# A change to a kernel

A Trainium2 kernel in raw Bass. Each change is traced through the code before it is run; then its result is given, and at the end why.

## The inputs

The reference program's inputs, by name, type and shape:

~~~text
L0_attn_x: float32 [8, 512, 256]
L0_attn_qkv_w: float32 [768, 256]
L0_attn_qkv_b: float32 [768]
L0_attn_w1w: float32 [64, 256]
L0_attn_w2w: float32 [64, 256]
L0_attn_r1w: float32 [64, 256]
L0_attn_r2w: float32 [64, 256]
L0_attn_memv_w: float32 [256, 256]
L0_attn_memv_b: float32 [256]
L0_attn_memg_w: float32 [16, 256]
L0_attn_memg_b: float32 [16]
L0_attn_mem_scale: float32 [16]
L0_attn_iter_mix: float32 []
L0_attn_out_w: float32 [256, 256]
L0_attn_out_b: float32 [256]
L0_attn_decay_logits: float32 [16]
L0_ffn_w1: float32 [4, 256, 1024]
L0_ffn_b1: float32 [4, 1024]
L0_ffn_w2: float32 [4, 1024, 256]
L0_ffn_b2: float32 [4, 256]
L0_ffn_wr: float32 [256, 4]
L0_ffn_br: float32 [4]
~~~

## The kernel

This version passes the check below. Parts that the changes do not touch are left out, as marked.

~~~python
from contextlib import ExitStack
import numpy as np
import concourse.bass as bass
from concourse import mybir
F32, F16, BF16, I32 = mybir.dt.float32, mybir.dt.float16, mybir.dt.bfloat16, mybir.dt.int32
ACT = mybir.ActivationFunctionType
ALU = mybir.AluOpType
AX = mybir.AxisListType
P = 128
B, T, D, H = 8, 512, 256, 16
DH = D // H
KC = D // P
# ... lines 13 to 15 left out
W_SCALE = 64.0
# ... lines 17 to 24 left out
E, F = 4, 1024
N = B * T
HC = F // P
ROWS = 256
TILES = 2 * N // ROWS + E - 1
# ... lines 30 to 43 stand in the diff
UNITS_STORED = (2, 3, 4, 0, 5, 1, 6, 7)
SCALED_BY = {0: "aaaa", 1: "aaaa", 2: "pppp", 3: "pppp", 4: "ppdp", 5: "ppdp", 6: "aapd", 7: "aapd", 8: "dada"}
CHUNK = 1024
CHUNKS = 4
# ... lines 48 to 72 left out
def stages_of_the_tail():
    tail = {
# ... lines 75 to 90 left out
        (16, 0): [("x1_rows", 2)], (16, 1): [("x1_rows", 3)],
# ... lines 92 to 97 stand in the diff
    def __init__(self, k, a, b):
# ... lines 99 to 106 left out
    def value(self):
        return self.k * self.a + self.b
def value(i):
    return i.value() if isinstance(i, Count) else i
class Counter:
    def __init__(self, eng, apart=False):
        self.eng, self.apart, self.k, self.product, self.sums, self.turn = eng, apart, None, {}, [], 0
    def __call__(self, count):
        if isinstance(count, int):
            return count
        eng = self.eng
# ... lines 118 to 137 left out
def attention_and_ffn(nc, x_tok, x_tr, w_proj, qk_bias, v_bias, mem_bias, gate_bias, mem_scale, iter_mix, decay_logits, w_out,
                      out_bias, w_route, b_route, w_1, b_1, w_2, b_2, out):
    ctx = ExitStack()
    with ctx:
        sb = lambda name, shape, dt: ctx.enter_context(nc.sbuf_tensor(name, shape, dt))
        ps = lambda name: ctx.enter_context(nc.psum_tensor(name, [P, 512], F32))
        sem = lambda name: ctx.enter_context(nc.semaphore(name))
        dram = lambda name, shape, dt: nc.dram_tensor(name, shape, dt, kind="Internal").ap()
# ... lines 146 to 148 left out
        slots = dram("slots", (E * REGION, ROW), F32)
        sums = dram("sums", (N + ROWS, D), F32)
        c_rows = dram("c_rows", (E, D), F32)
        def carve(arena, at, shape, dt):
            size = 4 if dt in (F32, I32) else 2
            n = int(np.prod(shape))
            flat = arena[:, at // 4:at // 4 + n * size // 4]
            flat = flat if dt == F32 else flat.bitcast(dt)
            if len(shape) > 1:
                axes = " ".join(f"a{m}" for m in range(len(shape)))
                flat = flat.rearrange(f"p ({axes}) -> p {axes}", **{f"a{m}": shape[m] for m in range(len(shape))})
            return flat, at + n * size
        arena_a = sb("arena_a", [P, 73728 // 4], F32)
        arena_b = sb("arena_b", [P, 59552 // 4], F32)
# ... lines 163 to 167 left out
        decay_t, at = carve(arena_a, at, (H, 2 * P), F32)
        mv_even, at = carve(arena_a, at, (C, D), F32)
        probs, after_probs = carve(arena_b, 0, (10, T), F32)
        w_stage, _ = carve(arena_b, 0, (KC, COL_END), F32)
        w_hi, at = carve(arena_b, after_probs, (KC, COL_END), F16)
        w_lo, at = carve(arena_b, at, (KC, COL_END), F16)
        x_f, at = carve(arena_b, at, (KC, T), F32)
# ... lines 175 to 178 left out
        qk_parts, at = carve(arena_b, at, (4, 2, T), F16)
        before_v_aug = at
        v_aug, at = carve(arena_b, at, (C, H, 32), F32)
        w_ffn, _ = carve(arena_a, 0, (E * CHUNKS * 2 * CHUNK,), F16)
        w_by_expert = w_ffn.rearrange("p (e w) -> p e w", e=E)
        w_raw, _ = carve(arena_a, 2 * 4 * CHUNK, (E * CHUNKS, CHUNK), F32)
        raw_chunks = lambda n, m=1: w_raw[:, n:n + m, :]
        g_hi, g_lo, xt_hi, xt_lo, rows_x, y_out = ([None, None] for _ in range(6))
        at = 0
# ... lines 188 to 190 left out
        g_32, at = carve(arena_b, at, (4, ROWS), F32)
        assert at <= after_probs
        at = after_probs
# ... lines 194 to 198 left out
        base, at = carve(arena_b, at, (E, D), F32)
        b2_all, at = carve(arena_b, at, (E, D), F32)
        c_sum, at = carve(arena_b, at, (D,), F32)
        tau, at = carve(arena_b, at, (TABLE,), F32)
        over, at = carve(arena_b, at, (TABLE,), F32)
        in_expert, at = carve(arena_b, at, (TABLE,), F32)
        tokens_of, at = carve(arena_b, at, (TABLE,), F32)
        rows_to, at = carve(arena_b, at, (TABLE,), F32)
        wrapped, at = carve(arena_b, at, (TABLE,), F32)
        past, at = carve(arena_b, at, (E - 1, TABLE,), F32)
        b1_now, at = carve(arena_b, at, (2, HC,), F32)
        gate_now, at = carve(arena_b, at, (2, 2,), F32)
        gate_part, at = carve(arena_b, at, (3, 2,), F32)
        token_now, at = carve(arena_b, at, (2, 2,), I32)
        ALL_BLOCKS = BLOCKS + KEPT_BLOCKS
        bst_f, at = carve(arena_b, at, (ALL_BLOCKS, 6), F32)
        mean_var_f, at = carve(arena_b, at, (ALL_BLOCKS, 2), F32)
# ... lines 216 to 234 stand in the diff
        mask_st = sb("mask_st", [P, P], BF16)
        mask_ts = sb("mask_ts", [P, T], F32)
        before = sb("before", [P, P], BF16)
# ... lines 238 to 250 left out
        tab_f = sb("tab_f", [P, 4, TABLE], F32)
        tab_i = sb("tab_i", [P, 3, TABLE], I32)
# ... lines 253 to 261 left out
        tile_no = sb("tile_no", [P, TABLE], F32)
        lane = sb("lane", [P, C], F32)
# ... lines 264 to 288 left out
        rows_kept = res_of[0]
# ... lines 290 to 325 left out
        place = sb("place", [P, C, E], F32)
# ... lines 327 to 336 left out
        n_tiles = sb("n_tiles", [P, E], F32)
        count = sb("count", [P, E], F32)
        more = sb("more", [P, E], F32)
        less_tiles = sb("less_tiles", [P, E], F32)
        last_tile = sb("last_tile", [P, 1], F32)
        st_ps = [ps(f"st{n}") for n in range(2)]
        sm_ps = [ps(f"sm{n}") for n in range(3)]
        pv_ps = ps("pv")
        y_ps = [pv_ps, sm_ps[2]]
        ms_ps = [ps(f"ms{n}") for n in range(2)]
# ... lines 347 to 378 left out
        rows_x_in = [sem(f"rows_x_in{n}") for n in range(2)]
        xt_ready, xt_hi_s, xt_lo_s, row_info, u_ready, gelu_done, ghi_done, hid_done = map(sem, (
            "xt_ready", "xt_hi_s", "xt_lo_s", "row_info", "u_ready", "gelu_done", "ghi_done", "hid_done"))
        y_ready, y_read, yg_done, added, b1_set, f_chain = map(sem, ("y_ready", "y_read", "yg_done", "added", "b1_set", "f_chain"))
# ... lines 383 to 387 left out
        kept_chain, kept_set, kept_rows_ready, same_done, kept_moved, kept_y_ready, kept_sum = map(sem, (
            "kept_chain", "kept_set", "kept_rows_ready", "same_done", "kept_moved", "kept_y_ready", "kept_sum"))
# ... lines 390 to 393 left out
        block = ctx.enter_context(nc.Block())
# ... lines 395 to 415 left out
        def tail(mine, t, point):
            for stage, n in tail_stages.get((t, point), ()) if isinstance(t, int) else ():
                if stage in mine:
                    mine[stage](n)
        def ffn_schedule(eng, tile, before_late):
            for t in range(UNROLLED):
                tile(t, t % 2, True, t > 0)
            before_late()
            with eng.Fori(0, (FIRST_KEPT - UNROLLED) // 2) as k:
                tile(Count(k, 2, UNROLLED), UNROLLED % 2, True, True)
                tile(Count(k, 2, UNROLLED + 1), 1 - UNROLLED % 2, True, True)
            for t in range(FIRST_KEPT, TILES):
                tile(t, t % 2, True, True)
            tile(TILES, TILES % 2, False, True)
        def place_of(n):
            return (n + C - 1) % C
        def blocks_for(engine, g):
            return [n for n in range(*GROUPS[g]) if SCALED_BY[n // UNIT][n % UNIT] == engine[0]]
        def done_by(engine, blocks):
            order = [n for g in range(len(GROUPS)) for n in blocks_for(engine, g)]
# ... lines 436 to 442 stand in the diff
            return (st_ps[0], st_ps[1], sm_ps[0], sm_ps[1])[hc % 4]
        maxima_blocks = (((0, 3, 0),), ((1, 3, 0),), ((0, 2, 0), (0, 0, 3 * P)), ((1, 2, 0), (1, 0, 3 * P)), ((0, 1, 0), (1, 1, 2 * P)))
        def later(i, n):
# ... lines 446 to 451 stand in the diff
        def _(sp):
            n_of = Counter(sp, apart=True)
            bc = lambda a, n: bass.AP(tensor=a.tensor, offset=0, ap=[[0, P], [1, n]])
            sp.dma_start(h_tmp[:, 0:1], decay_logits).then_inc(small_in, 16)
            sp.dma_start(alpha[:, 0:1], bc(iter_mix, 1)).then_inc(small_in, 16)
            def load_x(b):
                sp.dma_start(x_f[:, :, :], x_tr[:, bass.ds(value(b), 1), :, :].rearrange("p o k t -> p (o k) t")).then_inc(x_in, 16)
# ... lines 459 to 492 left out
            def rows_to_dram(a):
# ... lines 494 to 496 left out
                for m in range(4):
                    sp.wait_ge(qk_lo, n_of(4 * a + m + 1))
                    rows, order = ((q_rows, (1, 0)), (k_rows, (0, 1)))[m // 2]
# ... lines 500 to 510 left out
            def rows_from_dram(a, par, m):
# ... lines 512 to 518 left out
                for p in range(2):
# ... lines 520 to 522 left out
                    sp.dma_start(q[48:49, js], q_rows[p, 32:33, js]).then_inc(rows_in[m], 16)
# ... lines 524 to 531 stand in the diff
                    sp.wait_ge(order_done, 1)
                    for p in range(E):
                        expert_at.append(sp.value_load(order_i[0:1, p:p + 1], min_val=0, max_val=E - 1))
# ... lines 535 to 593 left out
            def tile(t, par, up, down):
                if up:
                    sp.wait_ge(xt_ready, n_of(t + 1))
                    sp.wait_ge(row_info, n_of(t + 1))
# ... lines 598 to 604 stand in the diff
                sp.wait_ge(scattered, 128 * B)
# ... lines 606 to 610 left out
            for n in range(2):
                sp.wait_ge(rows_x_in[n], 16 * ((TILES + 1 - n) // 2))
            sums_by_block = sums[0:N, :].rearrange("(c p) d -> p c d", p=P)
            out_by_block = out[0:N, :].rearrange("(c p) d -> p c d", p=P)
            sp.wait_ge(added, 32 * FIRST_KEPT)
            for n in (1, 0, 2, 3, 4):
                first, home = homes[n]
                sp.dma_start(home, sums_by_block[:, first:first + home.shape[1], :]).then_inc(fin_in[n], 16)
            for u in UNITS_STORED:
# ... lines 620 to 622 left out
                        sp.wait_ge(scaled, done_by(engine, blocks))
# ... lines 624 to 629 stand in the diff
            pool.memset(ident[:, :], 0.0).then_inc(pool_chain, 1)
# ... lines 631 to 635 left out
            def split_x(b, par):
                pool.wait_ge(xhi_done, n_of(b + 1))
                pool.tensor_tensor(x_lo[par][:, :, 2:], x_f[:, :, :], x_hi[par][:, :, 2:], ALU.subtract).then_inc(xlo_done, 1)
# ... lines 639 to 779 left out
            def tile(t, par, up, down):
                if down and not kept(t - 1):
                    for m in range(2):
                        pool.wait_ge(yg_done, n_of(2 * (t - 1) + m + 1))
                        if m == 0 and later(t, 2):
                            pool.wait_ge(added, n_of(32 * (t - 1)))
                        n_of.stand(t)
                        pool.indirect_dma_start(sums, bass.IndirectOffsetOnAxis(ap=token_now[:, 1 - par, m:m + 1], axis=0),
                                                y_out[1 - par][:, m, :], None, compute_op=ALU.add).then_inc(added, 16)
# ... lines 789 to 794 left out
# ... lines 795 to 832 stand in the diff
# ... lines 833 to 836 left out
            def split_x(a, par):
                act.wait_ge(x_in, n_of(16 * a + 16))
                act.activation(x_hi[par][:, :, 2:], x_f[:, :, :], ACT.Copy).then_inc(xhi_done, 1)
# ... lines 840 to 842 left out
            def weights(n):
# ... lines 844 to 847 left out
                act.activation(w_ffn[:, 2 * CHUNK * n:2 * CHUNK * n + CHUNK], raw_chunks(n)[:, 0, :], ACT.Copy, scale=W_SCALE).then_inc(whi_done, 1)
            def queries(a, m):
# ... lines 850 to 852 left out
                act.activation(qk_parts[:, m, 0, :], ms_ps[m % 2][:, :], ACT.Identity, bias=qk_b[:, m:m + 1]).then_inc(qk_hi, 1)
            def rows_high(t, par):
# ... lines 855 to 861 stand in the diff
# ... lines 862 to 964 left out
            act.activation(gb[:, :], b1_all[:, :, :].rearrange("p e c -> p (e c)"), ACT.Gelu).then_inc(gb_done, 1)
# ... lines 966 to 968 left out
            act.activation(gelu_warm[:, :], gb[:, 0:1], ACT.Gelu)
# ... lines 970 to 984 stand in the diff
# ... lines 985 to 987 left out
            def sums_of(g):
                first, end = GROUPS[g]
# ... lines 990 to 992 left out
                act.wait_ge(square_done, end - first)
                act.activation(sum_f[:, 0, first:end], sum_f[:, 0, first:end], ACT.Copy, scale=-1.0 / D).then_inc(square_done, 1)
            def squares_of(g):
                first, end = GROUPS[g]
# ... lines 997 to 999 left out
            def seed(g):
                first, end = GROUPS[g]
# ... lines 1002 to 1022 left out
        def _(pe):
# ... lines 1024 to 1032 left out
            def rows_of(t, par):
                if not later(t, 1):
                    pe.wait_ge(cs_read, 6 * B - 1)
                pe.wait_ge(rows_x_in[par], n_of(16 * half(t) + 16))
# ... lines 1037 to 1044 stand in the diff
                    reader = [(qk_lo, 4 * i + 3), (qk_lo, 4 * i + 4)]
# ... lines 1046 to 1204 left out
                def expert_of_nothing(_):
# ... lines 1206 to 1208 left out
                    for hc in range(HC):
                        for e in range(E):
                            rows = w2_raw[2 * e + hc // 4][:, hc % 4 // 2, D * (hc % 2):D * (hc % 2) + D]
# ... lines 1212 to 1228 left out
            for kc in range(KC):
                last = pe.matmul(pv_ps[:, 0:D], v_b[:, kc:kc + 1].broadcast_to([P, P]), w_o[:, kc, :], start=kc == 0, stop=kc == KC - 1)
            last.then_inc(bias_ready, 1)
            pe.wait_ge(w_hi_done, 2)
            pe.wait_ge(dve_const, 4)
# ... lines 1234 to 1251 stand in the diff
                    if hc >= 4 or later(t, 1):
                        pe.wait_ge(ghi_done, n_of(HC * t + hc - 3))
# ... lines 1254 to 1270 stand in the diff
                                             start=hc == 0 and m == 0 and n == 0, stop=hc == HC - 1 and n == 2, skip_group_check=True)
# ... lines 1272 to 1276 left out
                if up:
                    pe.wait_ge(xt_lo_s, n_of(t + 1))
# ... lines 1279 to 1285 left out
                    up_expert = bass.ds(pe.snap(expert_regs[1], min_val=0, max_val=E - 1), 1)
# ... lines 1287 to 1308 left out
        def _(dve):
# ... lines 1310 to 1362 left out
            def f(ins):
                links[0] += 1
                ins.then_inc(table_chain, 1)
            def f_wait():
                dve.wait_ge(table_chain, links[0])
# ... lines 1368 to 1403 left out
            def tiles_of(out, rows, more_rows):
                f(dve.tensor_scalar(n_tok, rows, more_rows, None, ALU.add))
                f_wait()
                f(dve.tensor_scalar(n_int, n_tok, ROWS.bit_length() - 1, None, ALU.arith_shift_right))
                f_wait()
                f(dve.tensor_copy(out, n_int))
                f_wait()
            def starts_of(tiles):
                f(dve.memset(starts[:, 0:1], 0.0))
                f(dve.tensor_copy(starts[:, 1:2], tiles[:, 0:1]))
                f_wait()
                for e in range(1, E):
                    f(dve.tensor_tensor(starts[:, e + 1:e + 2], starts[:, e:e + 1], tiles[:, e:e + 1], ALU.add))
                    f_wait()
            def by_position(out, n, first, steps):
                f(dve.tensor_scalar(out, past[:, 0, 0:n], steps[:, 0:1], first, ALU.mult, ALU.add))
                f_wait()
                for e in range(1, E - 1):
                    f(dve.scalar_tensor_tensor(out, past[:, e, 0:n], steps[:, e:e + 1], out, ALU.mult, ALU.add))
                    f_wait()
            def positions(at, n, now):
                for e in range(E - 1):
                    f(dve.tensor_scalar(past[:, e, 0:n], now, starts[:, e + 1:e + 2], None, ALU.is_ge))
                f_wait()
                f(dve.tensor_tensor(tab_f[:, 3, at:at + n], past[:, 0, 0:n], past[:, 1, 0:n], ALU.add))
                f_wait()
                f(dve.tensor_tensor(tab_f[:, 3, at:at + n], tab_f[:, 3, at:at + n], past[:, 2, 0:n], ALU.add))
                f_wait()
# ... lines 1432 to 1442 left out
            def early_table(part):
# ... lines 1444 to 1454 left out
                else:
                    f(dve.tensor_tensor(in_expert[:, 0:n], in_expert[:, 0:n], now, ALU.add))
                    f_wait()
                    f(dve.tensor_scalar(tokens_of[:, 0:n], in_expert[:, 0:n], float(ROWS), float(ROWS), ALU.mult, ALU.add))
                    experts(at, n)
                    f(dve.scalar_tensor_tensor(tab_f[:, 1, at:at + n], tab_f[:, 0, at:at + n], float(REGION), tokens_of[:, 0:n], ALU.mult, ALU.add))
                    f_wait()
# ... lines 1462 to 1468 stand in the diff
                    f_wait()
                    f(dve.scalar_tensor_tensor(early, early, 0.0, full, ALU.max, ALU.min))
# ... lines 1471 to 1502 stand in the diff
                    f_wait()
# ... lines 1504 to 1510 stand in the diff
                tl = [0]
# ... lines 1512 to 1722 left out
            def bias_for(t, par):
                if later(t, 2):
                    dve.wait_ge(ghi_done, n_of(HC * (t - 1)))
                dve.tensor_copy(b1_now[:, par, :].unsqueeze(1), b1_all[:, expert_of(t), :]).then_inc(b1_set, 1)
# ... lines 1727 to 1761 stand in the diff
                                rows_low(t + 1, 1 - par)
# ... lines 1763 to 1768 left out
                        if hc in (3, 7):
# ... lines 1770 to 1776 stand in the diff
                    dve.wait_ge(y_ready, n_of(t))
# ... lines 1778 to 1799 stand in the diff
                    if n >= BLOCKS:
                        dve.wait_ge(kept_sum, (n - BLOCKS) // 2 + 1)
# ... lines 1802 to 1804 left out
            def aggregates(g):
                first, end = GROUPS[g]
# ... lines 1807 to 1812 left out
            def squares_in(g):
                first, end = GROUPS[g]
                dve.wait_ge(square_done, 2 * (end - first) + 1)
                dve.tensor_scalar(rs_f[:, 0, first:end], sum_f[:, 1, first:end], 1.0 / D, LN_EPS, ALU.mult, ALU.add).then_inc(fin_var, 1)
            def deviations(g):
                first, end = GROUPS[g]
# ... lines 1819 to 1878 left out
def kernel(**inputs):
# ... lines 1880 to 1884 left out
    arrays, args = {}, []
# ... lines 1886 to 1892 stand in the diff
~~~

## The check

Each version is built for the chip and then run in the instruction-level simulator with its race detector on. The run must end, and the outputs must be finite and agree with the reference within bounds. A version can fail by a data race, a semaphore race, a deadlock, NaN or inf, wrong values, a read of memory that it has not written, or a refusal by the build. The simulator fills memory that was never written with NaN and refuses most reads of bytes that still belong to an earlier tile.

## Change 1, to the kernel above

~~~diff
--- before.py
+++ after.py
@@ -30,14 +30,16 @@
 TABLE = TILES + 2
 EARLY = (2 * (N - T) - E * (ROWS - 1) + ROWS - 1) // ROWS
 LATE = TABLE - EARLY
-UNROLLED = EARLY - 2
+UNROLLED = EARLY - 3
+HALVES = E - 1
+LATE_FULL = TILES - HALVES - EARLY
 SURE = 2 * (N - 2 * T) // E // ROWS
 REGION = ROWS + N
 ROW = D + 4
 BLOCKS = N // P
-KEPT = 2
-FIRST_KEPT = TILES - KEPT
-KEPT_BLOCKS = KEPT * ROWS // P
+FIRST_KEPT = TILES - HALVES
+KEPT_BLOCKS = HALVES
+KEPT_ROWS = KEPT_BLOCKS * P
 GROUPS = [(8, 16), (16, 24), (0, 8), (24, BLOCKS), (BLOCKS, BLOCKS + KEPT_BLOCKS)]
 SUMMED_BY_ACT, KEPT_GROUP = 2, 4
 UNIT = 4
@@ -92,6 +94,7 @@
         (17, 0): [("logits", 0)], (17, 1): [("gates", 0)],
         (18, 0): [("rank", 0)], (18, 1): [("late_table", 0), ("scatter", 0)],
         (19, 0): [("late_table", 1)], (19, 1): [("late_table", 2)], (20, 0): [("late_table", 3)], (20, 1): [("late_table", 4)],
+        (21, 0): [("late_table", 5)],
     }
     return tail
 class Count:
@@ -216,19 +219,27 @@
         rs_f, at = carve(arena_b, at, (4, ALL_BLOCKS), F32)
         shift_f, at = carve(arena_b, at, (ALL_BLOCKS,), F32)
         sum_f, at = carve(arena_b, at, (2, ALL_BLOCKS), F32)
-        token_kept, at = carve(arena_b, at, (KEPT, ROWS // P), I32)
-        again, at = carve(arena_b, at, (ROWS // P,), F32)
-        first_seen, at = carve(arena_b, at, (KEPT, ROWS // P), F32)
-        from_place, at = carve(arena_b, at, (KEPT, ROWS // P), F32)
-        place_kept, at = carve(arena_b, at, (KEPT, ROWS // P), F32)
-        token_out, at = carve(arena_b, at, (KEPT, ROWS // P), I32)
+        token_kept, at = carve(arena_b, at, (KEPT_BLOCKS,), I32)
+        again, at = carve(arena_b, at, (KEPT_BLOCKS - 1,), F32)
+        first_seen, at = carve(arena_b, at, (KEPT_BLOCKS,), F32)
+        from_place, at = carve(arena_b, at, (KEPT_BLOCKS,), F32)
+        place_kept, at = carve(arena_b, at, (KEPT_BLOCKS,), F32)
+        token_out, at = carve(arena_b, at, (KEPT_BLOCKS,), I32)
+        is_full, at = carve(arena_b, at, (LATE,), F32)
+        full_no, at = carve(arena_b, at, (LATE,), F32)
+        half_no, at = carve(arena_b, at, (LATE,), F32)
+        rows_from, at = carve(arena_b, at, (LATE,), F32)
+        part_of, at = carve(arena_b, at, (LATE,), F32)
+        odd, at = carve(arena_b, at, (E,), F32)
+        starts_odd, at = carve(arena_b, at, (E + 1,), F32)
+        full_end, at = carve(arena_b, at, (2,), F32)
         n_tok, at = carve(arena_b, at, (E,), I32)
         n_int, at = carve(arena_b, at, (E,), I32)
         starts, at = carve(arena_b, at, (E + 1,), F32)
         full, at = carve(arena_b, at, (E,), F32)
         early, at = carve(arena_b, at, (E,), F32)
         assert at <= before_v_aug
-        same, at = carve(arena_a, 4 * E * CHUNKS * CHUNK, (KEPT_BLOCKS, KEPT * ROWS), F32)
+        same, at = carve(arena_a, 4 * E * CHUNKS * CHUNK, (KEPT_BLOCKS, KEPT_ROWS), F32)
         assert at <= 73728
         ident = sb("ident", [P, P], F32)
         ident_b = sb("ident_b", [P, P], BF16)
@@ -436,7 +447,15 @@
             return max([order.index(n) + 1 for n in blocks if n in order], default=0)
         def half(t):
             return t // 2 if isinstance(t, int) else Count(t.k, t.a // 2, t.b // 2)
-        assert UNROLLED % 2 and not (FIRST_KEPT - UNROLLED) % 2 and KEPT == 2
+        assert not (FIRST_KEPT - UNROLLED) % 2
+        def rows_in_tile(t):
+            return P if kept(t) else ROWS
+        def slot_of(t):
+            return 1 if t == TILES - 1 else 0
+        def row_blocks(t):
+            return (slot_of(t),) if kept(t) else (0, 1)
+        def blocks_before(t):
+            return 2 * t if not isinstance(t, int) else 2 * min(t, FIRST_KEPT) + max(t - FIRST_KEPT, 0)
         def ms_bank(i, n):
             return ms_ps[1 if isinstance(i, int) and i == B + 1 else n % 2]
         def u_bank(hc):
@@ -446,6 +465,9 @@
             return (i if isinstance(i, int) else i.b) >= n
         def kept(t):
             return isinstance(t, int) and t >= FIRST_KEPT
+        def kept_column(n):
+            t = FIRST_KEPT + n
+            return rows_x[t % 2][:, slot_of(t), D:D + 1]
         def before_end(i, n):
             return not isinstance(i, int) or i + n < B
         @block.sync
@@ -524,8 +546,10 @@
                     sp.dma_start(k[0:16, js], k_rows[p, 0:16, js]).then_inc(rows_in[m], 16)
                     sp.dma_start(k[16:48, js], k_rows[p, 0:32, js]).then_inc(rows_in[m], 16)
             def load_rows(t, par):
-                first = sp.value_load(tab_i[0:1, 1, bass.ds(value(t), 1)], min_val=0, max_val=E * REGION - ROWS)
-                sp.dma_start(rows_x[par], slots[bass.ds(first, ROWS), :].rearrange("(r p) d -> p r d", p=P)).then_inc(rows_x_in[par], 16)
+                rows = rows_in_tile(t)
+                first = sp.value_load(tab_i[0:1, 1, bass.ds(value(t), 1)], min_val=0, max_val=E * REGION - rows)
+                to = rows_x[par] if rows == ROWS else rows_x[par][:, slot_of(t):slot_of(t) + 1, :]
+                sp.dma_start(to, slots[bass.ds(first, rows), :].rearrange("(r p) d -> p r d", p=P)).then_inc(rows_x_in[par], 16)
             expert_at = []
             def step(i, par, ab, c, t):
                 if isinstance(i, int) and i == B:
@@ -598,7 +622,7 @@
                     if not later(t, SURE - 1) and later(t, SURE - 2):
                         sp.wait_ge(scattered, 128 * (B - 1))
                         sp.wait_ge(table_done, 6)
-                    if not kept(t):
+                    if not isinstance(t, int) or t + 2 < TILES:
                         load_rows(t + 2, par)
                     tail(mine, t, 0)
             def before_late():
@@ -624,6 +648,7 @@
                 first, home = homes[home_of(UNIT * u)]
                 sp.dma_start(out_by_block[:, UNIT * u:UNIT * u + UNIT, :], home[:, UNIT * u - first:UNIT * u - first + UNIT, :]).then_inc(out_s, 16)
             sp.wait_ge(out_s, 16 * len(UNITS_STORED))
+            sp.wait_ge(kept_moved, 32 * KEPT_BLOCKS)
         @block.gpsimd
         def _(pool):
             n_of = Counter(pool)
@@ -795,38 +820,35 @@
             ffn_schedule(pool, tile, before_late)
             def places_of_kept_rows():
                 pool.wait_ge(same_done, KEPT_BLOCKS + 1)
-                pool.tensor_scalar(place_kept[:, :, :], lane[:, :].rearrange("p (k m) -> p k m", k=KEPT), float(N), None, ALU.add).then_inc(kept_chain, 1)
+                pool.tensor_scalar(place_kept[:, :], lane[:, 0:KEPT_BLOCKS], float(N), None, ALU.add).then_inc(kept_chain, 1)
                 pool.tensor_scalar(again[:, :], again[:, :], -1.0, 1.0, ALU.mult, ALU.add).then_inc(kept_chain, 1)
-                for k in range(KEPT):
-                    x = rows_x[(FIRST_KEPT + k) % 2]
-                    pool.tensor_scalar(first_seen[:, k, :], x[:, :, D], float(N), None, ALU.is_lt).then_inc(kept_chain, 1)
-                pool.wait_ge(kept_chain, 4)
-                pool.tensor_tensor(first_seen[:, 1, :], first_seen[:, 1, :], again[:, :], ALU.mult).then_inc(kept_chain, 1)
-                for k in range(KEPT):
-                    x = rows_x[(FIRST_KEPT + k) % 2]
-                    pool.tensor_tensor(from_place[:, k, :], x[:, :, D], place_kept[:, k, :], ALU.subtract).then_inc(kept_chain, 1)
-                pool.wait_ge(kept_chain, 7)
-                pool.tensor_tensor(from_place[:, :, :], from_place[:, :, :], first_seen[:, :, :], ALU.mult).then_inc(kept_chain, 1)
-                pool.wait_ge(kept_chain, 8)
-                pool.tensor_tensor(place_kept[:, :, :], from_place[:, :, :], place_kept[:, :, :], ALU.add).then_inc(kept_chain, 1)
+                for n in range(KEPT_BLOCKS):
+                    pool.tensor_scalar(first_seen[:, n:n + 1], kept_column(n), float(N), None, ALU.is_lt).then_inc(kept_chain, 1)
+                pool.wait_ge(kept_chain, 5)
+                pool.tensor_tensor(first_seen[:, 1:], first_seen[:, 1:], again[:, :], ALU.mult).then_inc(kept_chain, 1)
+                for n in range(KEPT_BLOCKS):
+                    pool.tensor_tensor(from_place[:, n:n + 1], kept_column(n), place_kept[:, n:n + 1], ALU.subtract).then_inc(kept_chain, 1)
                 pool.wait_ge(kept_chain, 9)
-                pool.tensor_copy(token_out[:, :, :], place_kept[:, :, :]).then_inc(kept_chain, 1)
-            pool.wait_ge(kept_set, KEPT)
+                pool.tensor_tensor(from_place[:, :], from_place[:, :], first_seen[:, :], ALU.mult).then_inc(kept_chain, 1)
+                pool.wait_ge(kept_chain, 10)
+                pool.tensor_tensor(place_kept[:, :], from_place[:, :], place_kept[:, :], ALU.add).then_inc(kept_chain, 1)
+                pool.wait_ge(kept_chain, 11)
+                pool.tensor_copy(token_out[:, :], place_kept[:, :]).then_inc(kept_chain, 1)
+            pool.wait_ge(kept_set, KEPT_BLOCKS)
             pool.wait_ge(added, 32 * FIRST_KEPT)
             for n in range(KEPT_BLOCKS):
-                pool.indirect_dma_start(rows_kept[:, n, 0:D], None, sums, bass.IndirectOffsetOnAxis(ap=token_kept[:, n // 2, n % 2:n % 2 + 1], axis=0)).then_inc(kept_moved, 16)
+                pool.indirect_dma_start(rows_kept[:, n, 0:D], None, sums, bass.IndirectOffsetOnAxis(ap=token_kept[:, n:n + 1], axis=0)).then_inc(kept_moved, 16)
             places_of_kept_rows()
             for g in range(len(GROUPS)):
                 for n in blocks_for("pool", g):
                     pool.wait_ge(fin_ready, g + 1)
                     pool.tensor_scalar(fin(n), fin(n), rs_f[:, 1, n:n + 1], shift_f[:, n:n + 1], ALU.mult, ALU.add).then_inc(scaled_pool, 1)
-            pool.wait_ge(kept_chain, 10)
+            pool.wait_ge(kept_chain, 12)
             pool.wait_ge(scaled_act, done_by("act", range(BLOCKS, BLOCKS + KEPT_BLOCKS)))
             pool.wait_ge(scaled_dve, done_by("dve", range(BLOCKS, BLOCKS + KEPT_BLOCKS)))
             pool.wait_ge(out_s, 16 * len(UNITS_STORED))
             for n in range(KEPT_BLOCKS):
-                pool.indirect_dma_start(out, bass.IndirectOffsetOnAxis(ap=token_out[:, n // 2, n % 2:n % 2 + 1], axis=0), rows_kept[:, n, 0:D], None).then_inc(kept_moved, 16)
-            pool.wait_ge(kept_moved, 32 * KEPT_BLOCKS)
+                pool.indirect_dma_start(out, bass.IndirectOffsetOnAxis(ap=token_out[:, n:n + 1], axis=0), rows_kept[:, n, 0:D], None).then_inc(kept_moved, 16)
         @block.scalar
         def _(act):
             n_of = Counter(act)
@@ -855,7 +877,8 @@
                 act.wait_ge(xt_ready, n_of(t + 1))
                 if later(t, 2):
                     act.wait_ge(u_ready, n_of(HC * (t - 1)))
-                act.activation(xt_hi[par], ms_ps[0][:, :].rearrange("p (k t) -> p k t", k=KC), ACT.Copy).then_inc(xt_hi_s, 1)
+                m = rows_in_tile(t)
+                act.activation(xt_hi[par][:, :, 0:m], ms_ps[0][:, :].rearrange("p (k t) -> p k t", k=KC)[:, :, 0:m], ACT.Copy).then_inc(xt_hi_s, 1)
             def step(i, par, ab, c, t):
                 def split_next(_):
                     if later(i, 1):
@@ -970,15 +993,16 @@
             def tile(t, par, up, down):
                 if up:
                     act.wait_ge(b1_set, n_of(t + 1))
+                    rows = rows_in_tile(t)
                     for hc in range(HC):
                         act.wait_ge(u_ready, n_of(HC * t + hc + 1))
                         if hc >= 4 or later(t, 1):
                             act.wait_ge(hid_done, n_of(HC * t + hc - 3))
-                        act.activation(g_32[:, hc % 4, :], u_bank(hc)[:, 0:ROWS], ACT.Gelu, bias=b1_now[:, par, hc:hc + 1],
+                        act.activation(g_32[:, hc % 4, 0:rows], u_bank(hc)[:, 0:rows], ACT.Gelu, bias=b1_now[:, par, hc:hc + 1],
                                        scale=1.0 / W_SCALE).then_inc(gelu_done, 1)
                         if hc == 0 and later(t, 2):
                             act.wait_ge(y_ready, n_of(t - 1))
-                        act.activation(g_hi[par][:, hc, :], u_bank(hc)[:, 0:ROWS], ACT.Gelu, bias=b1_now[:, par, hc:hc + 1],
+                        act.activation(g_hi[par][:, hc, 0:rows], u_bank(hc)[:, 0:rows], ACT.Gelu, bias=b1_now[:, par, hc:hc + 1],
                                        scale=1.0 / W_SCALE).then_inc(ghi_done, 1)
                         if hc == 4 and t != TILES - 1:
                             rows_high(t + 1, 1 - par)
@@ -1037,8 +1061,8 @@
                 if later(t, 1):
                     pe.wait_ge(xt_lo_s, n_of(t))
                 for kc in range(KC):
-                    for m in range(2):
-                        last = pe.transpose(ms_ps[0][:, kc * ROWS + m * P:kc * ROWS + (m + 1) * P], rows_x[par][:, m, kc * P:(kc + 1) * P], ident[:, :])
+                    for m, block in enumerate(row_blocks(t)):
+                        last = pe.transpose(ms_ps[0][:, kc * ROWS + m * P:kc * ROWS + (m + 1) * P], rows_x[par][:, block, kc * P:(kc + 1) * P], ident[:, :])
                 last.then_inc(xt_ready, 1)
             def step(i, par, ab, c, t):
                 if not later(i, 2):
@@ -1234,18 +1258,17 @@
             schedule(pe, step)
             def kept_tokens_to_rows():
                 for n in range(KEPT_BLOCKS):
-                    token_col = rows_x[(FIRST_KEPT + n // 2) % 2][:, n % 2, D:D + 1]
-                    last = pe.matmul(ms_ps[1][:, n * P:(n + 1) * P], token_col.broadcast_to([P, P]), ident[:, :], start=n == 0, stop=n == KEPT_BLOCKS - 1,
+                    last = pe.matmul(ms_ps[1][:, n * P:(n + 1) * P], kept_column(n).broadcast_to([P, P]), ident[:, :], start=n == 0, stop=n == KEPT_BLOCKS - 1,
                                      skip_group_check=True)
                 last.then_inc(kept_rows_ready, 1)
             def kept_sums():
                 pe.wait_ge(same_done, KEPT_BLOCKS)
-                for k in range(KEPT):
-                    pe.wait_ge(yg_done, 2 * (FIRST_KEPT + k + 1))
-                    for n in range(2):
-                        for to in range(KEPT_BLOCKS):
-                            last = pe.matmul(st_ps[to // 2][:, to % 2 * D:(to % 2 + 1) * D], same[:, 2 * k + n, to * P:(to + 1) * P], y_out[(FIRST_KEPT + k) % 2][:, n, :],
-                                             start=k == 0 and n == 0 and to % 2 == 0, stop=k == KEPT - 1 and n == 1, skip_group_check=True)
+                for n in range(KEPT_BLOCKS):
+                    t = FIRST_KEPT + n
+                    pe.wait_ge(yg_done, blocks_before(t + 1))
+                    for to in range(KEPT_BLOCKS):
+                        last = pe.matmul(st_ps[to // 2][:, to % 2 * D:(to % 2 + 1) * D], same[:, n, to * P:(to + 1) * P], y_out[t % 2][:, slot_of(t), :],
+                                         start=n == 0 and to % 2 == 0, stop=n == KEPT_BLOCKS - 1, skip_group_check=True)
                 last.then_inc(kept_y_ready, 1)
             def tile(t, par, up, down):
                 def first_layer(hc):
@@ -1254,17 +1277,17 @@
                     for kc in range(KC):
                         for n, (lo, xs) in enumerate(((0, xt_hi), (0, xt_lo), (1, xt_hi))):
                             at = CHUNK * (2 * kc + lo) + hc * P
-                            last = pe.matmul(u_bank(hc)[:, 0:ROWS], w_by_expert[:, up_expert, at:at + P], xs[par][:, kc, :],
+                            last = pe.matmul(u_bank(hc)[:, 0:rows_in_tile(t)], w_by_expert[:, up_expert, at:at + P], xs[par][:, kc, 0:rows_in_tile(t)],
                                              start=kc == 0 and n == 0, stop=kc == KC - 1 and n == 2)
                     last.then_inc(u_ready, 1)
                 def second_layer(hc):
                     if hc == 0 and not later(t, 2):
                         pe.wait_ge(o_evac, 4 * B)
                     if hc == 0 and later(t, 3):
-                        pe.wait_ge(y_read, n_of(2 * (t - 2)))
+                        pe.wait_ge(y_read, n_of(blocks_before(t - 2)))
                     pe.wait_ge(hid_done, n_of(HC * (t - 1) + hc + 1))
                     at = CHUNK * (2 * (hc // 4) + 4) + D * (hc % 4)
-                    for m in range(2):
+                    for m in range(len(row_blocks(t - 1))):
                         for n, (gs, lo) in enumerate(((g_hi, 0), (g_hi, 1), (g_lo, 0))):
                             last = pe.matmul(y_ps[1 - par][:, m * D:(m + 1) * D], gs[1 - par][:, hc, m * P:(m + 1) * P],
                                              w_by_expert[:, down_expert, at + lo * CHUNK:at + lo * CHUNK + D],
@@ -1462,7 +1485,7 @@
                     table_out(at, n)
             def late_table(part):
                 at, n = EARLY, LATE
-                tiles, change, tau_n = n_tiles[:, :], more[:, 0:E - 1], tau[:, 0:n]
+                place, fulls, change, flags = tile_no[:, 0:n], n_tiles[:, :], more[:, 0:E - 1], past[:, :, 0:n]
                 if part == 0:
                     dve.wait_ge(rank_read, 2 * B)
                     f(dve.tensor_scalar(early, starts[:, 0:E], -1.0, float(EARLY), ALU.mult, ALU.add))
@@ -1471,32 +1494,75 @@
                     counts_by_position()
                     f(dve.scalar_tensor_tensor(less_tiles[:, :], early, -float(ROWS), count[:, :], ALU.mult, ALU.add))
                     f_wait()
-                    tiles_of(tiles, less_tiles[:, :], float(ROWS - 1))
+                    f(dve.tensor_scalar(n_tok, less_tiles[:, :], float(P - 1), None, ALU.add))
+                    f_wait()
+                    f(dve.tensor_scalar(n_int, n_tok, P.bit_length() - 1, None, ALU.arith_shift_right))
+                    f_wait()
+                    f(dve.tensor_copy(odd, n_int))
+                    f(dve.tensor_scalar(n_tok, n_int, 1, None, ALU.arith_shift_right))
+                    f_wait()
+                    f(dve.tensor_copy(fulls, n_tok))
+                    f_wait()
+                    f(dve.scalar_tensor_tensor(odd, fulls, -2.0, odd, ALU.mult, ALU.add))
                 elif part == 1:
-                    starts_of(tiles)
-                    f(dve.tensor_scalar(over[:, 0:n], tile_no[:, 0:n], starts[:, E:E + 1], float(ROWS), ALU.is_ge, ALU.mult))
-                    f(dve.tensor_scalar(last_tile[:, :], starts[:, E:E + 1], -1.0, None, ALU.add))
-                    f_wait()
-                    f(dve.tensor_scalar(tau_n, tile_no[:, 0:n], last_tile[:, :], None, ALU.min))
+                    starts_of(fulls)
+                    f(dve.memset(starts_odd[:, 0:1], 0.0))
+                    f(dve.tensor_copy(starts_odd[:, 1:2], odd[:, 0:1]))
+                    f_wait()
+                    for e in range(1, E):
+                        f(dve.tensor_tensor(starts_odd[:, e + 1:e + 2], starts_odd[:, e:e + 1], odd[:, e:e + 1], ALU.add))
+                        f_wait()
+                    f(dve.scalar_tensor_tensor(full_end[:, 0:1], starts[:, E:E + 1], float(LATE_FULL + 1), starts[:, E:E + 1], ALU.is_ge, ALU.add))
+                    f(dve.tensor_scalar(full_end[:, 1:2], starts[:, E:E + 1], -1.0, None, ALU.add))
                     f_wait()
                 elif part == 2:
-                    positions(at, n, tau_n)
+                    f(dve.tensor_scalar(is_full, place, full_end[:, 0:1], None, ALU.is_lt))
+                    f(dve.tensor_scalar(full_no, place, full_end[:, 1:2], None, ALU.min))
+                    f(dve.tensor_scalar(half_no, place, full_end[:, 0:1], None, ALU.subtract))
+                    f_wait()
+                    for e in range(E - 1):
+                        f(dve.scalar_tensor_tensor(flags[:, e], full_no, starts[:, e + 1:e + 2], is_full, ALU.is_ge, ALU.mult))
+                    f_wait()
+                    for e in range(E - 1):
+                        f(dve.scalar_tensor_tensor(flags[:, e], half_no, starts_odd[:, e + 1:e + 2], flags[:, e], ALU.is_ge, ALU.add))
+                    f(dve.tensor_scalar(over[:, 0:n], half_no, starts_odd[:, E:E + 1], float(ROWS), ALU.is_ge, ALU.mult))
+                    f_wait()
+                    f(dve.tensor_tensor(tab_f[:, 3, at:at + n], flags[:, 0], flags[:, 1], ALU.add))
+                    f_wait()
+                    f(dve.tensor_tensor(tab_f[:, 3, at:at + n], tab_f[:, 3, at:at + n], flags[:, 2], ALU.add))
+                    f_wait()
+                elif part == 3:
+                    f(dve.tensor_tensor(change, starts[:, 2:E + 1], starts[:, 1:E], ALU.subtract))
+                    f_wait()
+                    by_position(in_expert[:, 0:n], n, starts[:, 1:2], change)
+                    f(dve.tensor_tensor(full_no, full_no, in_expert[:, 0:n], ALU.subtract))
+                    f(dve.tensor_tensor(early, early, fulls, ALU.add))
+                    f_wait()
+                    f(dve.tensor_tensor(full_no, full_no, is_full, ALU.mult))
                     f(dve.tensor_tensor(change, early[:, 1:E], early[:, 0:E - 1], ALU.subtract))
                     f_wait()
-                    f(dve.tensor_tensor(change, change, tiles[:, 0:E - 1], ALU.subtract))
-                    f_wait()
                     by_position(in_expert[:, 0:n], n, early[:, 0:1], change)
-                elif part == 3:
-                    f(dve.tensor_tensor(in_expert[:, 0:n], in_expert[:, 0:n], tau_n, ALU.add))
+                    f(dve.tensor_tensor(in_expert[:, 0:n], in_expert[:, 0:n], full_no, ALU.add))
+                    f(dve.scalar_tensor_tensor(part_of, place, float(LATE_FULL + 1), is_full, ALU.is_ge, ALU.mult))
+                    f_wait()
+                    f(dve.tensor_scalar(part_of, part_of, float(P), None, ALU.mult))
+                    f_wait()
+                    f(dve.scalar_tensor_tensor(rows_from, in_expert[:, 0:n], float(ROWS), part_of, ALU.mult, ALU.add))
+                elif part == 4:
+                    f(dve.scalar_tensor_tensor(part_of, place, float(LATE_FULL), is_full, ALU.is_lt, ALU.mult))
                     f(dve.tensor_tensor(change, count[:, 1:E], count[:, 0:E - 1], ALU.subtract))
                     f_wait()
-                    f(dve.tensor_scalar(rows_to[:, 0:n], in_expert[:, 0:n], float(ROWS), float(ROWS), ALU.mult, ALU.add))
+                    f(dve.tensor_scalar(part_of, part_of, float(P), float(P), ALU.mult, ALU.add))
                     by_position(tokens_of[:, 0:n], n, count[:, 0:1], change)
+                    f(dve.tensor_tensor(rows_to[:, 0:n], rows_from, part_of, ALU.add))
+                    f(dve.tensor_scalar(half_no, place, float(LATE_FULL), float(P), ALU.is_ge, ALU.mult))
+                    f_wait()
                     f(dve.tensor_tensor(tokens_of[:, 0:n], tokens_of[:, 0:n], rows_to[:, 0:n], ALU.min))
                     f_wait()
-                    f(dve.tensor_tensor(rows_to[:, 0:n], rows_to[:, 0:n], tokens_of[:, 0:n], ALU.subtract))
-                    f_wait()
-                    f(dve.tensor_tensor(tab_f[:, 2, at:at + n], rows_to[:, 0:n], over[:, 0:n], ALU.add))
+                    f(dve.tensor_tensor(tokens_of[:, 0:n], tokens_of[:, 0:n], half_no, ALU.add))
+                    f(dve.scalar_tensor_tensor(over[:, 0:n], rows_from, float(ROWS), over[:, 0:n], ALU.add, ALU.add))
+                    f_wait()
+                    f(dve.tensor_tensor(tab_f[:, 2, at:at + n], over[:, 0:n], tokens_of[:, 0:n], ALU.subtract))
                 else:
                     experts(at, n)
                     f(dve.scalar_tensor_tensor(tab_f[:, 1, at:at + n], tab_f[:, 0, at:at + n], float(REGION), tokens_of[:, 0:n], ALU.mult, ALU.add))
@@ -1504,7 +1570,8 @@
                     table_out(at, n)
             def rows_low(t, par):
                 dve.wait_ge(xt_hi_s, n_of(t + 1))
-                dve.tensor_tensor(xt_lo[par], ms_ps[0][:, :].rearrange("p (k t) -> p k t", k=KC), xt_hi[par], ALU.subtract).then_inc(xt_lo_s, 1)
+                m = rows_in_tile(t)
+                dve.tensor_tensor(xt_lo[par][:, :, 0:m], ms_ps[0][:, :].rearrange("p (k t) -> p k t", k=KC)[:, :, 0:m], xt_hi[par][:, :, 0:m], ALU.subtract).then_inc(xt_lo_s, 1)
             def step(i, par, ab, c, t):
                 res = res_of[par]
                 NT = 2 * C + 3
@@ -1727,35 +1794,37 @@
             def tile(t, par, up, down):
                 def row_gates():
                     dve.wait_ge(rows_x_in[par], n_of(16 * half(t) + 16))
-                    x, at = rows_x[par], bass.ds(value(t), 1)
+                    first, m = (slot_of(t), 1) if kept(t) else (0, 2)
+                    x, at = rows_x[par][:, first:first + m, :], bass.ds(value(t), 1)
                     if kept(t):
-                        dve.tensor_copy(token_kept[:, t - FIRST_KEPT, :], x[:, :, D]).then_inc(kept_set, 1)
+                        dve.tensor_copy(token_kept[:, t - FIRST_KEPT:t - FIRST_KEPT + 1], x[:, :, D]).then_inc(kept_set, 1)
                     else:
                         if later(t, 2):
                             dve.wait_ge(added, n_of(32 * (t - 1)))
                         dve.tensor_copy(token_now[:, par, :], x[:, :, D]).then_inc(f_chain, 1)
-                    dve.tensor_scalar(gate_part[:, 0, :], x[:, :, D + 3], tab_f[:, 0, at], None, ALU.is_equal).then_inc(f_chain, 1)
-                    dve.tensor_scalar(gate_part[:, 2, :], lane[:, 0:2], tab_f[:, 2, at], None, ALU.is_ge).then_inc(f_chain, 1)
+                    dve.tensor_scalar(gate_part[:, 0, 0:m], x[:, :, D + 3], tab_f[:, 0, at], None, ALU.is_equal).then_inc(f_chain, 1)
+                    dve.tensor_scalar(gate_part[:, 2, 0:m], lane[:, 0:m], tab_f[:, 2, at], None, ALU.is_ge).then_inc(f_chain, 1)
                     dve.wait_ge(f_chain, n_of(links_of(t) + 3))
-                    dve.tensor_tensor(gate_part[:, 1, :], gate_part[:, 0, :], x[:, :, D + 2], ALU.mult).then_inc(f_chain, 1)
+                    dve.tensor_tensor(gate_part[:, 1, 0:m], gate_part[:, 0, 0:m], x[:, :, D + 2], ALU.mult).then_inc(f_chain, 1)
                     dve.wait_ge(f_chain, n_of(links_of(t) + 4))
-                    dve.tensor_tensor(gate_part[:, 1, :], gate_part[:, 1, :], x[:, :, D + 1], ALU.add).then_inc(f_chain, 1)
+                    dve.tensor_tensor(gate_part[:, 1, 0:m], gate_part[:, 1, 0:m], x[:, :, D + 1], ALU.add).then_inc(f_chain, 1)
                     dve.wait_ge(f_chain, n_of(links_of(t) + 5))
-                    dve.tensor_tensor(gate_now[:, par, :], gate_part[:, 1, :], gate_part[:, 2, :], ALU.mult).then_inc(row_info, 1)
+                    dve.tensor_tensor(gate_now[:, par, first:first + m], gate_part[:, 1, 0:m], gate_part[:, 2, 0:m], ALU.mult).then_inc(row_info, 1)
                 def kept_tokens_beside(n):
                     dve.wait_ge(kept_rows_ready, 1)
-                    dve.tensor_scalar(same[:, n, :], ms_ps[1][:, :], rows_x[(FIRST_KEPT + n // 2) % 2][:, n % 2, D:D + 1], None, ALU.is_equal).then_inc(same_done, 1)
+                    dve.tensor_scalar(same[:, n, :], ms_ps[1][:, 0:KEPT_ROWS], kept_column(n), None, ALU.is_equal).then_inc(same_done, 1)
                 if up:
                     for hc in range(HC):
                         if hc == 0 and later(t, 2):
                             dve.wait_ge(y_ready, n_of(t - 1))
                         dve.wait_ge(gelu_done, n_of(HC * t + hc + 1))
                         dve.wait_ge(ghi_done, n_of(HC * t + hc + 1))
-                        dve.tensor_tensor(g_lo[par][:, hc, :], g_32[:, hc % 4, :], g_hi[par][:, hc, :], ALU.subtract).then_inc(hid_done, 1)
+                        rows = rows_in_tile(t)
+                        dve.tensor_tensor(g_lo[par][:, hc, 0:rows], g_32[:, hc % 4, 0:rows], g_hi[par][:, hc, 0:rows], ALU.subtract).then_inc(hid_done, 1)
                         if t == TILES - 1:
                             if hc == 1:
                                 row_gates()
-                            if hc >= 4:
+                            if 4 <= hc < 4 + KEPT_BLOCKS:
                                 kept_tokens_beside(hc - 4)
                         else:
                             if hc == 4:
@@ -1770,7 +1839,8 @@
                             tail(mine, t, hc // 4)
                 if not up:
                     dve.wait_ge(same_done, KEPT_BLOCKS)
-                    dve.tensor_reduce(again[:, :], same[:, 2:4, 0:ROWS], AX.X, ALU.max).then_inc(same_done, 1)
+                    dve.tensor_reduce(again[:, 0:1], same[:, 1, 0:P], AX.X, ALU.max)
+                    dve.tensor_reduce(again[:, 1:2], same[:, 2, 0:2 * P], AX.X, ALU.max).then_inc(same_done, 1)
                     statistics(8, 16)
                     aggregates(0)
                 if down:
@@ -1778,22 +1848,23 @@
                     if not later(t, 2):
                         dve.wait_ge(base_done, 1)
                     if later(t, 3):
-                        dve.wait_ge(added, n_of(32 * (t - 2)))
+                        dve.wait_ge(added, n_of(32 * (t - 2) if not isinstance(t, int) else 32 * min(t - 2, FIRST_KEPT)))
                     expert, y = expert_of(t - 1), y_out[1 - par]
-                    for m in range(2):
-                        dve.scalar_tensor_tensor(y[:, m:m + 1, :], y_ps[1 - par][:, m * D:(m + 1) * D].unsqueeze(1), 1.0 / W_SCALE, base[:, expert, :],
+                    for m, block in enumerate(row_blocks(t - 1)):
+                        dve.scalar_tensor_tensor(y[:, block:block + 1, :], y_ps[1 - par][:, m * D:(m + 1) * D].unsqueeze(1), 1.0 / W_SCALE, base[:, expert, :],
                                                  ALU.mult, ALU.add).then_inc(y_read, 1)
-                    for m in range(2):
-                        dve.wait_ge(y_read, n_of(2 * (t - 1) + m + 1))
+                    for m, block in enumerate(row_blocks(t - 1)):
+                        dve.wait_ge(y_read, n_of(blocks_before(t - 1) + m + 1))
                         if m == 0:
                             dve.wait_ge(row_info, n_of(t))
-                        dve.tensor_scalar(y[:, m, :], y[:, m, :], gate_now[:, 1 - par, m:m + 1], None, ALU.mult).then_inc(yg_done, 1)
+                        dve.tensor_scalar(y[:, block, :], y[:, block, :], gate_now[:, 1 - par, block:block + 1], None, ALU.mult).then_inc(yg_done, 1)
             def kept_rows():
                 dve.wait_ge(kept_moved, 16 * KEPT_BLOCKS)
                 dve.wait_ge(kept_y_ready, 1)
-                for k in range(KEPT):
-                    rows = rows_kept[:, 2 * k:2 * k + 2, 0:D]
-                    dve.tensor_tensor(rows, st_ps[k][:, :].rearrange("p (m d) -> p m d", d=D), rows, ALU.add).then_inc(kept_sum, 1)
+                for k in range(2):
+                    m = min(2, KEPT_BLOCKS - 2 * k)
+                    rows = rows_kept[:, 2 * k:2 * k + m, 0:D]
+                    dve.tensor_tensor(rows, st_ps[k][:, 0:m * D].rearrange("p (m d) -> p m d", d=D), rows, ALU.add).then_inc(kept_sum, 1)
             seen = [0]
             def statistics(first, end):
                 for n in range(first, end):
@@ -1886,7 +1957,7 @@
     for name in _INS:
         arrays[name] = np.ascontiguousarray(laid[name])
         args.append(nc.dram_tensor(name, arrays[name].shape, mybir.dt.from_np(arrays[name].dtype), kind="ExternalInput").ap())
-    args.append(nc.dram_tensor("out", (N + KEPT * ROWS, D), F32, kind="ExternalOutput").ap())
+    args.append(nc.dram_tensor("out", (N + KEPT_ROWS, D), F32, kind="ExternalOutput").ap())
     attention_and_ffn(nc, *args)
     result = run_bass_kernel_spmd(nc, [arrays], core_ids=[0])
     return result.results[0]["out"][0:N].reshape(B, T, D)
~~~

### Trace

1. Hunks in order.
- Constants: `UNROLLED = EARLY - 3`, `HALVES = 3`, `FIRST_KEPT = TILES - HALVES`, `KEPT_BLOCKS = 3`.
- The tail gains `(21, 0): late_table 5`.
- Kept arrays are re-carved, with eight new table arrays; `same` shrinks.
- Helpers `rows_in_tile`, `slot_of`, `row_blocks`, `blocks_before`, `kept_column`.
- SP: `load_rows` takes 128 or 256 rows; the load guard changes; the last `kept_moved` wait moves from Pool to SP.
- Pool: kept places use 3 columns, and the `kept_chain` counts change.
- Act: `xt_hi`, `g_32`, `g_hi` are narrowed.
- PE: transposes, `kept_sums` and both layers are narrowed.
- DVE: `late_table` is rewritten; `rows_low`, `row_gates`, `again`, y evacuation and `kept_rows` change.
- `out` becomes N + 384 rows.

2. Numbers. TILES = 32 + 3 = 35, TABLE = 37, EARLY = 6403 // 256 = 25, LATE = 12, LATE_FULL = 7, UNROLLED = 22, FIRST_KEPT = 32. The loop has (32 - 22) // 2 = 5 trips, so t is 22..31 as `Count`; 32, 33, 34 are ints. Parity is even/odd from 22. `half` gives 11 + k for both tiles of a trip, which matches `rows_x_in` of each parity. Stage (21, 0) lies inside the unrolled tiles, before tile 23 loads place 25.

3. Does the late table cover every case? Late rows are 1792, or 14 halves, plus at most 3 from rounding. The (fulls, odd) pairs are (7,0), (6,2), (5,4), (7,1), (6,3), (8,0), (7,2), (6,4), (8,1), (7,3). For fulls = 8, `full_end` is 9 and place 8 takes `full_no` = min(8, 7) with `part_of` 128: the second half. For (6,4), halves sit at places 6..9, and place 6 is a 256-row tile with `rows_to = rows_from + 128`. Every pair fits in 7 + 3 places.

4. Table arithmetic. `by_position` over starts gives starts[e+1]; `full_no` minus that, plus `early + fulls`, is early[e] + full_no - starts[e]. The start slot is min(count, rows_to), plus 128 for places 7 and above, so a 128-row tile ends at token min - 1, as a 256-row tile does. `tab_f` row 2 is rows_from + 256 + over - start, which masks rows below rows_from; with `over` it is at least 256, so every lane fails. The values hold.

5. Are the DVE steps ordered? Reads of new values follow an `f_wait`. `part_of` is read by the last op of part 3 and rewritten first in part 4 without an `f_wait`. That is write-after-read on one engine; the Trainium skill's VectorE page describes a strict FIFO with a drain between operations, and the hazard it warns of is read-after-write; what orders this pair is `row_gates`, which runs between the two parts and waits on `f_chain` for DVE operations issued after part 3. The local `place` shadows the SBUF tensor only inside `late_table`, where all lines stand printed.

6. Semaphores. `yg_done` reaches 64 after tile 31, then 65, 66, 67; `kept_sums` waits `blocks_before(33..35)` = 65, 66, 67. `y_read` at t = 35 waits 65, which tile 32's block supplies. `added` ends at 32 * 32, and DVE caps its wait with `min(t - 2, FIRST_KEPT)`. `kept_chain`: 2 + 3 = 5, then 6, then 9, 10, 11, 12, all matching. `same_done` gives 3 + 1. `kept_moved` reaches 48 before DVE reads; scatters follow the scaling waits, and SP waits 96. `kept_sum` needs 1, 1, 2 and gets 2. `links_of` is left out.

7. `again`: the first `tensor_reduce` carries no increment; only the second raises `same_done`. Pool then reads both columns. VectorE's queue is strict FIFO and the second reduction starts after the first has drained, so the count covers both; the risk is small.

8. Buffers of tile 34. It loads `rows_x[0][:, 1:2, :]` at SP tile 32, after `xt_ready` 33 and `row_info` 33. Tile 32 keeps slot 0, so `kept_column(0)` survives. `y_out[0]` and `gate_now[:, 0]` use the same slots. In `st_ps[0]`, `to` 0 starts and clears the bank; `to` 1 finds clear bits and overwrites, per the Trainium skill's PSUM page. `st_ps[1]` starts with `to` 2.

9. What size is each kept tile actually loaded at? `kept(t)` is `isinstance(t, int) and t >= FIRST_KEPT`. Tiles 32 and 33 are loaded by SP's tiles 30 and 31, in the last loop trip, where `t + 2` is a `Count`. So `rows_in_tile` returns 256 and `to` is all of `rows_x[par]`. But the table's first row for places 7 and 8 is min + 128, made for a 128-row load. The load therefore covers tokens min - 128 .. min + 127.

10. Are the upper 128 rows written? For an ordinary odd half, rows_to reaches count, so min = count, and the tokens read are count .. count + 127: slots past the expert's last row. Only the split of an eighth full tile keeps some of them valid. The earlier table always ended a load at min - 1, so it never touched slots past the count. `slots` is an internal DRAM tensor of 17408 rows; no printed line fills it beyond the scatter. Any initial fill is in lines left out.

11. Does anything consume the upper half? At tile 31, still a `Count`, PE runs `rows_of(t + 1)` with `row_blocks` = (0, 1), so it transposes slot 1 of `rows_x[0]` into `ms_ps[0]` columns `m * P` with m = 1. Act copies all 256 columns to `xt_hi[0]`, and `rows_low` subtracts them. Tile 32 is then an int: `first_layer` uses columns 0:128 only, and tile 34 replaces slot 1. So values do not reach an output, but NaN passes through PE, Act and DVE on the way. Tile 33's slot 1 is not transposed, since tile 32 calls with int 33.

12. Bounds: min + 128 exceeds `E * REGION - ROWS` only for a last-expert count above 3968, which is improbable with top-2 routing.

13. Weighing. Counts, slots, table arithmetic and kept sums close. The open place is the 256-row load of tiles 32 and 33, whose upper half lies past the counts and, for tile 32, is pushed through the transpose. If the rows were never filled, the simulator's NaN turns up in `xt_hi` and `xt_lo` before any output is formed; if hidden lines fill `slots`, the version passes. The forecast is NaN on the way, with never-written memory as its cause, held with moderate confidence.

Verdict before the run: it produces NaN or inf (chance of passing: 46 in 100).

### Result

The version produced NaN or inf.

~~~text
NonfiniteError: slots has 33280 nan elements, 50%
~~~

## Trying a fix

Step 9 found it: tiles 32 and 33 load ROWS rows. A load is 256 x 260 = 66560 elements; the message's 33280, 50%, are 128 unwritten rows of slots. The repair must make both load indices ints, so tiles 30 and 31 leave the loop, which also narrows the transpose.

~~~diff
--- before.py
+++ after.py
@@ -433,8 +433,8 @@
                 tile(t, t % 2, True, t > 0)
             before_late()
-            with eng.Fori(0, (FIRST_KEPT - UNROLLED) // 2) as k:
+            with eng.Fori(0, (FIRST_KEPT - UNROLLED) // 2 - 1) as k:
                 tile(Count(k, 2, UNROLLED), UNROLLED % 2, True, True)
                 tile(Count(k, 2, UNROLLED + 1), 1 - UNROLLED % 2, True, True)
-            for t in range(FIRST_KEPT, TILES):
+            for t in range(FIRST_KEPT - 2, TILES):
                 tile(t, t % 2, True, True)
             tile(TILES, TILES % 2, False, True)
~~~

The loop makes 4 trips for tiles 22 to 29; tiles 30 to 34 are ints, so loads 32 and 33 take 128 rows that end at token min - 1. Semaphore totals and parity stay the same. Risks are registers for two more unrolled tiles, left-out lines that depend on the loop, and the first `tensor_reduce` into `again`, which raises no semaphore and may show as a race. The fault itself should be gone, and passing is more likely than not. Chance of passing: 72 in 100.

The patched version passed the check.

The pass bears out that the surplus rows of the 256-row loads of tiles 32 and 33 were the fault, though the message does not say which of the two loads failed. Neither the registers nor the first `tensor_reduce` stopped the run; the patched version was not run on a chip. It cures the fault and keeps the change, giving up one loop trip for two more unrolled tiles. "must make both load indices ints" is false: writing the unscattered rows of `slots` before the loads would also remove the unwritten read. A Python row count passed to `load_rows` inside the loop would not serve, since each load in the loop body also fetches earlier tiles, which need 256 rows.

## Why change 1 failed

The rule that decides is the check's own: a plain DMA's read of a float source that was never written, here of `slots`, fails where it is made, whether or not its values are used later. `kept(t)` is true only for an int, so a `Count` always takes `ROWS` rows. Before the change that was harmless: every tile had 256 rows and every load ended at min - 1.

By the code only the checker objects: tile 32's surplus slot is transposed into columns that tile 32 never uses, and tile 34 overwrites it; tile 33's is not transposed. A chip would read stale rows, unused (not run).

The trace in hindsight. Step 9 decided it, with step 10: the run settles step 10's doubt, since the unscattered rows were unfilled.

Step 13 is false in "turns up in `xt_hi` and `xt_lo`", and step 11 in "NaN passes through PE, Act and DVE on the way": the message names `slots`, at the load. Step 7 is false in "starts after the first has drained": the Trainium skill's VectorE page says that an op that is not held starts earlier, and both reductions start in quadrant 0. The patched version keeps that pair and passed. Step 5 places "strict FIFO" on the VectorE page; the PSUM and TensorE pages state it.

Step 10 rested on left-out lines for the fill, step 6 for `links_of`, and step 12 on improbable routing.

To carry over. Where a size is chosen by a test that is true only for Python-int tile numbers, check prefetches such as `t + 2` and `t + 1` issued from a dynamic loop's last trip, and compare the size moved there with the table entry it reads.
